# A change to a kernel

A Trainium2 kernel in raw Bass. Each change is traced through the code before it is run; then its result is given, and at the end why.

## The inputs

From the reference program:

~~~python
kernel_name = 'mk_decoder_postln_d4_seqx_r8_9a095b'
~~~

The reference program's inputs, by name, type and shape:

~~~text
x: float32 [16, 128, 128]
ctx_1024: float32 [16, 128, 128]
mask_BxSxS2_ik1: int32 [16, 128, 128]
mask_BxS2_if1: int32 [16, 128]
L0_attn_W_ih: float32 [80, 128]
L0_attn_W_hh: float32 [80, 20]
L0_attn_b_ih: float32 [80]
L0_attn_b_hh: float32 [80]
L0_attn_W_mu: float32 [3, 20]
L0_attn_b_mu: float32 [3]
L0_attn_W_sig: float32 [1, 20]
L0_attn_b_sig: float32 [1]
L0_xattn_Wq: float32 [128, 128]
L0_xattn_bq: float32 [128]
L0_xattn_Wk: float32 [128, 128]
L0_xattn_bk: float32 [128]
L0_xattn_Wv: float32 [128, 128]
L0_xattn_bv: float32 [128]
L0_xattn_Wo: float32 [128, 128]
L0_xattn_bo: float32 [128]
L0_ffn_g_info: float32 [12, 2, 128]
L0_ffn_W_qkv: float32 [128, 384]
L0_ffn_W_proj: float32 [128, 128]
L0_ffn_b_proj: float32 [128]
L1_attn_Wqkv: float32 [384, 128]
L1_attn_bqkv: float32 [384]
L1_attn_Wout: float32 [128, 128]
L1_attn_bout: float32 [128]
L1_attn_gamma: float32 [128]
L1_attn_beta: float32 [128]
L1_xattn_Wq: float32 [128, 128]
L1_xattn_bq: float32 [128]
L1_xattn_Wk: float32 [128, 128]
L1_xattn_bk: float32 [128]
L1_xattn_Wv: float32 [128, 128]
L1_xattn_bv: float32 [128]
L1_ffn_ln1_g: float32 [128]
L1_ffn_ln1_b: float32 [128]
L1_ffn_w1: float32 [512, 128]
L1_ffn_b1: float32 [512]
L1_ffn_ln2_g: float32 [512]
L1_ffn_ln2_b: float32 [512]
L1_ffn_w2: float32 [128, 512]
L1_ffn_b2: float32 [128]
L2_attn_q_w1: float32 [128, 512]
L2_attn_q_b1: float32 [512]
L2_attn_q_w2: float32 [512, 128]
L2_attn_q_b2: float32 [128]
L2_attn_k_w1: float32 [128, 512]
L2_attn_k_b1: float32 [512]
L2_attn_k_w2: float32 [512, 128]
L2_attn_k_b2: float32 [128]
L2_attn_v_w1: float32 [128, 512]
L2_attn_v_b1: float32 [512]
L2_attn_v_w2: float32 [512, 128]
L2_attn_v_b2: float32 [128]
L2_attn_proj_w: float32 [128, 128]
L2_attn_proj_b: float32 [128]
L2_xattn_Wq: float32 [128, 128]
L2_xattn_bq: float32 [128]
L2_xattn_Wk: float32 [128, 128]
L2_xattn_bk: float32 [128]
L2_xattn_Wv: float32 [128, 128]
L2_xattn_bv: float32 [128]
L2_xattn_Wo: float32 [128, 128]
L2_xattn_bo: float32 [128]
L2_ffn_ln1_g: float32 [128]
L2_ffn_ln1_b: float32 [128]
L2_ffn_w1: float32 [512, 128]
L2_ffn_b1: float32 [512]
L2_ffn_ln2_g: float32 [512]
L2_ffn_ln2_b: float32 [512]
L2_ffn_w2: float32 [128, 512]
L2_ffn_b2: float32 [128]
L3_attn_Wq: float32 [128, 128]
L3_attn_bq: float32 [128]
L3_attn_Wk: float32 [128, 8]
L3_attn_bk: float32 [8]
L3_attn_Wv: float32 [128, 8]
L3_attn_bv: float32 [8]
L3_attn_Wo: float32 [128, 128]
L3_attn_bo: float32 [128]
L3_xattn_ln_m_g: float32 [128]
L3_xattn_ln_m_b: float32 [128]
L3_xattn_ln_l_g: float32 [128]
L3_xattn_ln_l_b: float32 [128]
L3_xattn_Wq: float32 [128, 1024]
L3_xattn_Wkv: float32 [128, 2048]
L3_xattn_Wout: float32 [1024, 128]
L3_ffn_Wg: float32 [8, 128]
L3_ffn_W1: float32 [8, 512, 128]
L3_ffn_b1: float32 [8, 512]
L3_ffn_Wo: float32 [128, 256]
L3_ffn_bo: float32 [128]
~~~

## The kernel

This version passes the check below. Parts that the changes do not touch are left out, as marked.

~~~python
import math
from contextlib import ExitStack
import numpy as np
import concourse.bass as bass
from concourse import mybir
F32 = mybir.dt.float32
BF16 = mybir.dt.bfloat16
I32 = mybir.dt.int32
ACT = mybir.ActivationFunctionType
ALU = mybir.AluOpType
AXX = mybir.AxisListType.X
BATCH, TOK, DIM, HEADS = 16, 128, 128, 16
HD = DIM // HEADS
PAD = 32
GROUPS = HEADS * PAD // 128
# ... lines 16 to 18 left out
EXPERTS, XH, XD = 8, 16, 64
LN_EPS = 1e-5
# ... lines 21 to 23 left out
SCALE = 1.0 / math.sqrt(HD)
(S_LSTM, S_X0, S_SIM, S_REG, S_LIN, S_X1, S_FF1, S_MLP, S_SELF2, S_X2, S_FF2, S_MQA, S_LAT, S_GATE,
 S_MOE) = range(15)
def nth(run, i, s, each=1, part=None):
    part = each if part is None else part
    return i * (2 * each) + ((run * BATCH + s) * each + part)
class Columns:
    def __init__(self, *sizes):
        self.at, end = {}, 0
# ... lines 33 to 36 left out
    def __call__(self, name, of=0, width=None):
# ... lines 38 to 53 left out
CONST = Columns(("ident", 128), ("rel", 128), ("tri", 128), ("triT", 128), ("causal", 128),
# ... lines 55 to 57 left out
VAUG = slice(0, 512)
ARENA = 11200
ATT = Columns(("kept", 512), ("x", 128), ("c", 128), ("xcT", 128), ("qT", 128), ("kT", 128),
              ("wide", 512), ("P", 2048), ("PT", 2048), ("O", 128), ("OnT", 128), ("r", 128),
              ("m", 16), ("rec", 16), ("stats", 8), ("mv", 4), ("rstd", 1), ("m2", 4),
              ("regq", REG_ROWS))
QKV_KEPT = ATT.size
assert QKV_KEPT + PAIRS * 384 <= ARENA
MLP_SEQS = 4
MLP_GROUPS = BATCH // MLP_SEQS
# ... lines 68 to 70 left out
LAT = Columns(("n", 256), ("nT", 256), ("qT", 1024), ("kT", 2048),
# ... lines 72 to 87 left out
def decoder(nc, x_tok, x_T, ctx_tok, ctx_T, mask, mask_row, w_early, w_late, w_rest, bias, cols, rows,
            const, out, last=S_MOE):
    ctx = ExitStack()
    with ctx:
        def sb(name, shape, dt=F32):
            return ctx.enter_context(nc.sbuf_tensor(name, shape, dt))
        def sem(name):
            return ctx.enter_context(nc.semaphore(name))
        x_all = sb("x_all", [128, BATCH, DIM])
        xT_all = sb("xT_all", [128, BATCH, TOK])
        ctx_all = xT_all
        ctxT_all = sb("ctxT_all", [128, BATCH, TOK])
        maskadd = sb("maskadd", [128, BATCH, TOK], BF16)
# ... lines 101 to 107 left out
        C = sb("C", [128, CONST.size])
        arena = [sb(f"arena{s}", [128, ARENA]) for s in range(2)]
        ident_b = sb("ident_b", [128, 128], BF16)
        causal_b = sb("causal_b", [128, 128], BF16)
        ones_b = sb("ones_b", [128, 128], BF16)
# ... lines 113 to 115 left out
        small = sb("small", [128, 112])
        bcols = sb("bcols", [128, COLS.size])
        gates = sb("gates", [LSTM_H, 5, BATCH])
        prod = sb("prod", [LSTM_H, 2, BATCH])
        hid = [sb(f"hid{k}", [128, BATCH]) for k in range(2)]
        mu_cols = sb("mu_cols", [128, 4, BATCH])
# ... lines 122 to 128 stand in the diff
        mrow = sb("mrow", [128, BATCH, TOK], BF16)
        ps = [[ctx.enter_context(nc.psum_tensor(f"ps{s}_{k}", [128, 512], F32)) for k in range(4)]
              for s in range(2)]
        ident = C[:, CONST("ident")]
        def cst(name):
            return C[:, CONST(name)]
        def heads(ap, h=4):
            return ap.rearrange("p (h k) -> p h k", h=h)
# ... lines 137 to 145 left out
        seq_done = sem("seq_done")
# ... lines 147 to 167 left out
        staged = sem("staged")
        xT_ps = sem("xT_ps")
        xT_sb = sem("xT_sb")
        y_ps = sem("y_ps")
        var_ok = sem("var_ok")
        rstd_ok = sem("rstd_ok")
        qkv_ps = sem("qkv_ps")
        qk_sb = sem("qk_sb")
        wide_ok = sem("wide_ok")
        v_sb = sem("v_sb")
        s_ps = sem("s_ps")
# ... lines 179 to 181 left out
        pT_sb = sem("pT_sb")
        oT_ps = sem("oT_ps")
        oT_sb = sem("oT_sb")
        o_ps = sem("o_ps")
        o_sb = sem("o_sb")
# ... lines 187 to 198 stand in the diff
        sim_mid = sem("sim_mid")
        sim_pool = sem("sim_pool")
        sim_rows = sem("sim_rows")
# ... lines 202 to 236 left out
        f_var = sem("f_var")
# ... lines 238 to 250 left out
        g_in = sem("g_in")
# ... lines 252 to 256 left out
        mlp_out = sem("mlp_out")
        mlp_kept = sem("mlp_kept")
# ... lines 259 to 291 left out
        def v_(s, cols, name, of=0, width=None):
            return arena[s][:, cols(name, of, width)]
        def add_bias(out_ap, name, of=0, width=None, stop=True):
            return nc.tensor.matmul(out_ap, ones_b[:, :], bias3[:, BIAS(name, of, width)],
                                    start=False, stop=stop, skip_group_check=True)
        def stage_x(pool, sub, cols, with_ctx=None, i=None):
# ... lines 298 to 305 left out
        def rstd(pool, wait_sem, done_sem, run, i, s, cols, n=1, d=0):
            pool.wait_ge(wait_sem, nth(run, i, s + d))
            nc.gpsimd.tensor_tensor(v_(s, cols, "rstd", 0, n), v_(s, cols, "mv", 1, 2 * n - 1)[:, ::2] if n > 1
                                    else v_(s, cols, "mv", 1, 1),
                                    cst("minushalf")[:, 0:n], ALU.pow).then_inc(done_sem, 1)
        def stats(dve, s, cols, src, width=128, at=0):
            nc.vector.bn_stats(v_(s, cols, "stats", 0, 6), src)
            dve.drain()
            nc.vector.bn_aggr(v_(s, cols, "mv", at, 2), v_(s, cols, "stats", 0, 6))
            dve.drain()
            mv = v_(s, cols, "mv", at + 1, 1)
            return nc.vector.tensor_scalar(mv, mv, LN_EPS, None, ALU.add)
        def norm(dve, s, cols, dst, src, at=0):
            return nc.vector.tensor_scalar(dst, src, v_(s, cols, "mv", 2 * at, 1),
                                           v_(s, cols, "rstd", at, 1), ALU.subtract, ALU.mult)
        def norm_affine(dve, s, cols, dst, src, gamma, beta, at=0):
            nc.vector.scalar_tensor_tensor(dst, src, v_(s, cols, "mv", 2 * at, 1), R[:, ROWS(gamma)],
                                           ALU.subtract, ALU.mult)
            dve.drain()
            return nc.vector.scalar_tensor_tensor(dst, dst, v_(s, cols, "rstd", at, 1), R[:, ROWS(beta)],
                                                  ALU.mult, ALU.add)
        def stage_ahead(pool, sub, cols):
            def stage(i, d):
# ... lines 329 to 341 left out
        def tail_stats(dve, run, i, s, cols, y, x=None):
            dve.wait_ge(y_ps, nth(run, i, s))
            nc.vector.tensor_tensor(v_(s, cols, "r"), y, v_(s, cols, "x") if x is None else x, ALU.add)
            dve.drain()
            stats(dve, s, cols, v_(s, cols, "r")).then_inc(var_ok, 1)
        def tail_norm(dve, run, i, s, cols):
            dve.wait_ge(rstd_ok, nth(run, i, s))
            norm(dve, s, cols, x_of(i, s), v_(s, cols, "r")).then_inc(seq_done, 1)
        def transpose_x(pe, sub, i, s, cols, src="x", bank=0):
            pe.wait_ge(staged, nth(staged_run[sub], i, s))
# ... lines 352 to 359 stand in the diff
            front(0, 0)
            with eng.Fori(0, PAIRS - 1) as i:
                body(i, True)
            body(PAIRS - 1, False)
        def x_at(src, i, n):
            return src[:, bass.ds(i * 2 + n, 1), :].rearrange("p a d -> p (a d)")
        def widen(eng, s, dst, src):
            of = WIDE_Q if dst == "P" else 0
            return eng.tensor_tensor(heads(v_(s, ATT, dst, of, 512)),
                                     v_(s, ATT, src).unsqueeze(1).broadcast_to([128, 4, 128]),
                                     cst("tilemask").unsqueeze(2).broadcast_to([128, 4, 128]),
                                     ALU.mult)
        def att_pool(pool, sub, kind):
            a = att_run[sub]
            def stage(i, d):
# ... lines 375 to 411 left out
        def att_pe(pe, sub, kind, W, name, bias_name, mask_kind, out_w=384, out_name=None):
            out_name = out_name or name
            xt, a = xt_run.get(sub), att_run[sub]
            def front_x(i, d):
                if kind != "kept":
                    for s in range(2):
                        pe.wait_ge(staged, nth(staged_run[sub], i, s + d))
                        nc.tensor.transpose(ps[s][2][:, 0:128], v_(s, ATT, "x"), ident).then_inc(xT_ps, 1)
# ... lines 420 to 454 left out
                        mm = nc.tensor.matmul(ps[s][t][:, :], v_(s, ATT, "kT" if kind == "linear" else "qT")[rows, :],
                                              v_(s, ATT, "wide", 0, 512)[rows, :], start=True,
                                              stop=mask_kind is None, skip_group_check=True)
# ... lines 458 to 511 left out
                    nc.tensor.transpose(ps[s][1][:, 0:128], v_(s, ATT, "O"), ident).then_inc(on_ps, 1)
# ... lines 513 to 517 left out
                    nc.tensor.matmul(yb, v_(s, ATT, "OnT"), W[:, name_cols(out_name, out_w, 128)],
                                     start=True, stop=False, skip_group_check=True)
# ... lines 520 to 532 left out
            def front_x(i, d):
                if kind != "kept":
                    for s in range(2):
                        act.wait_ge(xT_ps, nth(xt, i, s + d))
                        nc.scalar.copy(v_(s, ATT, "xcT", 0, 128), ps[s][2][:, 0:128]).then_inc(xT_sb, 1)
# ... lines 538 to 593 left out
        def qkT_of(s):
            a = ATT.at["qT"][0]
            return arena[s][:, a:a + 256]
        def att_dve(dve, sub, kind):
# ... lines 598 to 602 left out
                        nc.vector.tensor_scalar(v_(s, ATT, "P", 0, 256), ps[s][3][:, 0:256], 0.0, None,
                                                ALU.min).then_inc(lin_min, 1)
# ... lines 605 to 617 left out
                        nc.vector.scalar_tensor_tensor(qk, ps[s][3][:, 0:256], 0.0, v_(s, ATT, "P", 0, 256),
                                                       ALU.max, ALU.add)
# ... lines 620 to 624 left out
            def body(i, ahead):
# ... lines 626 to 629 left out
                            nc.vector.tensor_tensor(heads(v_(s, ATT, "PT", 512 * t, 512)), heads(ps[s][t][:, :]),
                                                    cst("triT").unsqueeze(1).broadcast_to([128, 4, 128]),
                                                    ALU.mult).then_inc(pT_sb, 1)
# ... lines 633 to 645 left out
                            nc.vector.tensor_tensor(heads(v_(s, ATT, "P", 512 * t, 512)), heads(ps[s][t][:, :]),
                                                    m[:, 4 * t:4 * t + 4].unsqueeze(2).broadcast_to([128, 4, 128]),
                                                    ALU.subtract).then_inc(s_sub, 1)
                if sub == S_REG:
                    reg_dve(dve, i)
                for s in range(2):
# ... lines 652 to 664 left out
                    O = v_(s, ATT, "O").rearrange("p (h d) -> p h d", d=HD)
# ... lines 666 to 669 left out
                        nc.vector.tensor_tensor(v_(s, ATT, "O"), v_(s, ATT, "O"), ps[s][3][:, 0:128],
                                                ALU.add).then_inc(o_sb, 1)
# ... lines 672 to 686 left out
                if kind == "linear":
                    for s in range(2):
# ... lines 689 to 694 left out
                        stats(dve, s, ATT, r).then_inc(var_ok, 1)
# ... lines 696 to 701 left out
        def in_turn(eng, step, last):
            step(0, 0, before=False)
            step(0, 1)
            with eng.Fori(1, PAIRS - 1) as i:
                step(i, 0)
                step(i, 1)
# ... lines 708 to 1001 stand in the diff
        mid_run = {S_LSTM: 0, S_LAT: 1}
        tail_run = {S_LSTM: 0, S_X0: 1, S_REG: 2, S_X1: 3, S_SELF2: 4, S_X2: 5,
                    S_MQA: 6, S_LAT: 7, S_MOE: 8}
        def name_cols(name, of=0, width=None):
            c = W_EARLY if name in W_EARLY.at else W_REST if name in W_REST.at else W_LATE
            return c(name, of, width)
        def reg_dve_q(dve, i, a):
            for s in range(2):
                dve.wait_ge(qk_sb, nth(a, i, s))
# ... lines 1011 to 1025 left out
                nc.tensor.transpose(ps[s][3][:, 0:REG_ROWS], v_(s, ATT, "P", 0, 128)[0:REG_ROWS, :],
                                    ident[0:REG_ROWS, 0:REG_ROWS]).then_inc(reg_T, 1)
        def reg_output(pe, i):
            for s in range(2):
                pe.wait_ge(reg_Tsb, nth(0, i, s))
                va = arena[s][:, VAUG].rearrange("p (h d) -> p h d", h=HEADS)
                nc.tensor.matmul(ps[s][2][0:REG_ROWS, 0:128], v_(s, ATT, "P", 128, REG_ROWS), va[:, :, 0:HD],
                                 start=True, stop=True, skip_group_check=True).then_inc(reg_o, 1)
# ... lines 1034 to 1063 left out
                nc.vector.tensor_tensor(v_(s, ATT, "P", 256, 128)[0:REG_ROWS, :], ps[s][2][0:REG_ROWS, 0:128],
                                        cst("blockmask")[0:REG_ROWS, :], ALU.mult).then_inc(reg_om, 1)
# ... lines 1066 to 1093 left out
        def W_of(name, of=0, width=None):
# ... lines 1095 to 1109 left out
        def start_dve(dve):
# ... lines 1111 to 1127 left out
            nc.vector.tensor_copy(mid, b)
            dve.drain()
            nc.vector.tensor_tensor(lo, b, mid, ALU.subtract).then_inc(bias_cut, 1)
# ... lines 1131 to 1136 stand in the diff
            nc.vector.tensor_scalar(hh[:, 0:60], hh[:, 0:60], 0.25, None, ALU.mult)
            nc.vector.tensor_scalar(hh[:, 60:80], hh[:, 60:80], 0.5, None, ALU.mult)
            nc.vector.tensor_scalar(ms, ms, 0.5, None, ALU.mult)
            dve.drain()
            dve.sem_inc(const_b, 1)
# ... lines 1142 to 1166 left out
        def start_pool(pool):
# ... lines 1168 to 1173 left out
            step = 14
# ... lines 1175 to 1188 left out
            nc.gpsimd.tensor_tensor(small[:, 32:48], small[:, 16:32], cst("minushalf"), ALU.pow)
# ... lines 1190 to 1218 left out
        STEPS, HALF = 16, 8
# ... lines 1220 to 1351 left out
            nc.vector.tensor_tensor(scan_t[:, 2, :], scan_t[:, 2, :], cst("step")[0:BATCH, :], ALU.mult)
# ... lines 1353 to 1413 left out
                    nc.tensor.transpose(ps[s][0][:, 0:128], v_(s, ATT, "P", 128, 128), ident).then_inc(pos_T, 1)
# ... lines 1415 to 1417 left out
                    nc.tensor.matmul(ps[s][1][:, 0:128], v_(s, ATT, "PT", 0, 128), v_(s, ATT, "x"),
                                     start=True, stop=True).then_inc(y_ps, 1)
# ... lines 1420 to 1423 left out
                    nc.vector.tensor_tensor(v_(s, ATT, "P", 128, 128), v_(s, ATT, "P", 0, 128), cst("tri"),
                                            ALU.mult).then_inc(pos_masked, 1)
# ... lines 1426 to 1447 left out
        def sim_sp(sp):
            sp.wait_ge(sim_mid, 5)
            sp.wait_ge(sim_pool, 1)
            for side in range(2):
                for r in range(2):
                    q = 32 * side + 16 * r
                    sp.dma_start(pos_rows[r:r + 1, side, :, :], pos64T[q:q + 16, :]).then_inc(rows_in, 16)
        def sim_pe(pe):
            with pe.Fori(0, PAIRS) as i:
                for s in range(2):
                    transpose_x(pe, S_SIM, i, s, ATT)
                for s in range(2):
                    pe.wait_ge(xT_sb, nth(xt_run[S_SIM], i, s))
                    pe.wait_ge(seq_done, nth(S_SIM, i, s))
                    nc.tensor.matmul(ps[s][1][:, 0:128], v_(s, ATT, "xcT", 0, 128), WA[:, W_EARLY("reg", 0, 128)],
                                     start=True, stop=True).then_inc(sim_q, 1)
            pe.wait_ge(sim_mid, 1)
            nc.tensor.transpose(ps[0][0][0:16, 0:128], small[:, 48:64], ident).then_inc(sim_rows, 1)
            pe.wait_ge(sim_mid, 2)
            nc.tensor.transpose(ps[0][1][0:2, 0:16], small[0:16, 64:66], ident[0:16, 0:16]).then_inc(sim_rows, 1)
# ... lines 1468 to 1470 left out
            nc.tensor.transpose(ps[0][3][0:64, 0:128], pos64[:, :, :].rearrange("p a b -> p (a b)"), ident).then_inc(sim_rows, 1)
# ... lines 1472 to 1576 left out
            def front_x(i, d):
                for s in range(2):
                    pe.wait_ge(staged, nth(staged_run[S_X1], i, s + d))
                    nc.tensor.transpose(ps[s][2][:, 0:128], v_(s, ATT, "x"), ident).then_inc(xT_ps, 1)
# ... lines 1581 to 1616 left out
            def front_x(i, d):
                for s in range(2):
                    act.wait_ge(xT_ps, nth(xt_run[S_X1], i, s + d))
                    nc.scalar.copy(v_(s, ATT, "xcT", 0, 128), ps[s][2][:, 0:128]).then_inc(xT_sb, 1)
            def front_qkv(i, d):
                for s in range(2):
                    act.wait_ge(w_qk, nth(0, i, s + d))
                    nc.scalar.copy(v_(s, ATT, "wide", 0, 384), ps[s][1][:, 0:384]).then_inc(w_qk_sb, 1)
# ... lines 1625 to 1729 left out
        def ff1_dve(dve):
            for k in f1_steps():
# ... lines 1732 to 1767 left out
                nc.vector.tensor_scalar(v, v, LN_EPS, None, ALU.add).then_inc(f_var, 1)
        F2_X, F2_H, F2_IN, F2_N, F2_R, F2_OUT = 3, 2, 1, 1, 2, 3
        f2_beta = ps[1][3]
        def f2_(n, name, of=0, width=None):
            c = FF2(name, of, width)
            return arena[n % 2][:, QKV_KEPT + c.start:QKV_KEPT + c.stop]
        def f2_steps():
            return range(-F2_X, BATCH + F2_OUT)
        def f2_count(k):
# ... lines 1777 to 1784 stand in the diff
                    taken = 1 if k < 0 else 2 if k < F2_R else 3
                    pool.wait_ge(f_var, LIN_STEPS + F1_STEPS + f2_count(k))
                    nc.gpsimd.tensor_tensor(f2_(k, "rstd", 0, taken), f2_(k, "mv", 1, 2 * taken - 1)[:, ::2],
                                            cst("minushalf")[:, 0:taken], ALU.pow).then_inc(f_rstd, 1)
                if has(k):
                    pool.wait_ge(g_mid, k + 1)
                    nc.gpsimd.tensor_tensor(f2_(k, "n"), f2_(k, "n"), R[:, ROWS("ff2_g2")], ALU.mult).then_inc(g_gain, 1)
                    pool.wait_ge(seq_done, ready(S_FF2, k))
                    nc.gpsimd.tensor_tensor(f2_(k, "xb"), x_all[:, k, :], R[:, ROWS("ff2_down")], ALU.add).then_inc(f_xb, 1)
# ... lines 1794 to 1957 left out
            def rows(t):
                return slice(32 * t, 32 * t + 32)
# ... lines 1960 to 2008 left out
            def output(n):
                pe.wait_ge(lin_on_sb, n + 1)
                nc.tensor.matmul(x_bank[:, 128:256], lin_(n, "OnT"), W_of("lin", 384, 128), start=True, stop=False,
                                 skip_group_check=True)
                add_bias(x_bank[:, 128:256], "lin", 384, 128).then_inc(f_y, 1)
# ... lines 2014 to 2197 left out
        XSCALE = 1.0 / math.sqrt(XD)
# ... lines 2199 to 2364 left out
            def last(i, s):
                pe.wait_ge(l_yread, nth(0, i, s - 2))
                output(i, s)
# ... lines 2368 to 2393 left out
            def turned(i, s, u):
                for x in range(2):
                    act.wait_ge(l_T, nth(0, i, s, 8, 2 * u + x + 1))
                    nc.scalar.copy(PT_of(s, u, x), score_bank(u, x)[:, :]).then_inc(l_Tsb, 1)
            def output(i, s, d, hf):
                z = (s + d) % 2
                act.wait_ge(l_o, nth(0, i, s + d, 2, hf + 1))
                nc.scalar.copy(v_(z, LAT, "O", 512 * hf, 512), half_bank(2 * hf)[:, :]).then_inc(l_osb, 1)
# ... lines 2402 to 2418 left out
            def last(i, s):
                output(i, s, -1, 1)
# ... lines 2421 to 2435 left out
            def normed(i, s, d):
                z = (s + d) % 2
                dve.wait_ge(mid_rstd, nth(mid_run[S_LAT], i, s + d))
                norm(dve, z, LAT, v_(z, LAT, "n", 0, 128), x_at(ctx_all, i, s + d), 0)
                norm(dve, z, LAT, v_(z, LAT, "n", 128, 128), x_at(x_all, i, s + d), 1).then_inc(h_sb, 1)
# ... lines 2441 to 2467 left out
            def added(i, s):
                z = (s + 1) % 2
                r = v_(z, LAT, "r")
                dve.wait_ge(y_ps, nth(tail_run[S_LAT], i, s - 1))
                nc.vector.tensor_tensor(r, chunk_bank("y")[:, 0:128], x_at(x_all, i, s - 1), ALU.add).then_inc(l_yread, 1)
# ... lines 2473 to 2476 left out
            def finish(i, s):
                z = (s + 1) % 2
                dve.wait_ge(rstd_ok, nth(tail_run[S_LAT], i, s - 1))
                norm(dve, z, LAT, x_at(x_all, i, s - 1), v_(z, LAT, "r")).then_inc(seq_done, 1)
# ... lines 2481 to 2519 left out
            def last(i, s):
                added(i, s)
                tail(s)
                finish(i, s)
# ... lines 2524 to 2904 left out
    def turned(w):
        h = w.reshape(*w.shape[:-1], -1, HD)
        return np.concatenate([h[..., 2:4], h[..., 0:2], h[..., 4:]], -1).reshape(w.shape)
# ... lines 2908 to 2960 left out
~~~

## The check

Each version is built for the chip and then run in the instruction-level simulator with its race detector on. The run must end, and the outputs must be finite and agree with the reference within bounds. A version can fail by a data race, a semaphore race, a deadlock, NaN or inf, wrong values, a read of memory that it has not written, or a refusal by the build. The simulator fills memory that was never written with NaN and refuses most reads of bytes that still belong to an earlier tile. The race detector takes semaphore waits and drains, with what follows from them, as order. Queue order serves between TensorE's matmuls and transposes, except in the row-tile case below; on another engine it does not order a compute instruction's write after an earlier compute instruction's read, whatever the distance. It also counts as data races, when nothing orders them, two engines on one PSUM bank and 32-partition quadrant, reads included; two matmuls from different row tiles of one tiling mode into one bank and quadrant; and two Pool instructions in which different Q7 cores both read or both write the same 16 partitions, the cores being counted from each operand's start partition. A wait on an engine's compute instruction covers its earlier compute instructions. Most reads of SBUF or PSUM bytes last written under another tensor's name are refused, padding included.

## Change 1, to the kernel above

~~~diff
--- before.py
+++ after.py
@@ -122,7 +122,8 @@
         pos_rows = xT_all[:, :, :].rearrange("p b t -> p (b t)").bitcast(BF16).rearrange(
             "p (a b t) -> p a b t", a=2, b=BATCH)
         m_cols = [sb(f"m_cols{s}", [128, 128], BF16) for s in range(2)]
-        m_mask = [sb(f"m_mask{s}", [128, TOK], BF16) for s in range(2)]
+        m_rows = [sb(f"m_rows{s}", [128, 128], BF16) for s in range(2)]
+        pick_b = sb("pick_b", [128, 4, 128], BF16)
         pos_q = [arena[s][:, QKV_KEPT + 1024:QKV_KEPT + 1088].bitcast(BF16) for s in range(2)]
         comb = sb("comb", [128, BATCH, EXPERTS])
         comb_sum = sb("comb_sum", [128, BATCH])
@@ -187,12 +188,10 @@
         on_ps = sem("on_ps")
         on_sb = sem("on_sb")
         q_wide = sem("q_wide")
-        s_max = sem("s_max")
         m_cut = sem("m_cut")
         mT_ps = sem("mT_ps")
-        m_fold = sem("m_fold")
+        mT_sb = sem("mT_sb")
         sT_ps = sem("sT_ps")
-        mask_sb = sem("mask_sb")
         y_read = sem("y_read")
         sim_q = sem("sim_q")
         sim_sb = sem("sim_sb")
@@ -352,8 +351,8 @@
             nc.tensor.transpose(ps[s][bank][:, 0:128], v_(s, cols, src), ident).then_inc(xT_ps, 1)
         ORDER = (1, 2, 3, 0)
         BIASED = (1, 3)
-        WIDE_Q, OT, FOLD, TURN = 0, 512, 1024, 1280
-        T_ORDER = (2, 3, 0, 1)
+        WIDE_Q, OT, TURN = 0, 512, 1280
+        T_ORDER = (2, 0, 3, 1)
         def ready(sub, b):
             return BATCH * (sub - 1) + b + 3
         def pairs(eng, front, body):
@@ -708,294 +707,295 @@
             step(PAIRS - 1, 0, ahead=False)
             step(PAIRS - 1, 1, ahead=False, after=False)
             last(PAIRS - 1, 2)
+        def has(n):
+            return 0 <= n < BATCH
+        def att_steps():
+            return range(-2, BATCH + 2)
+        def of_run(run, n, each=1, part=None):
+            return (run * BATCH + n) * each + (each if part is None else part)
+        def own_heads(s):
+            return arena[s][:, VAUG].rearrange("p (h d) -> p h d", h=HEADS)
+        def kept_of(n, m):
+            at = QKV_KEPT + 384 * (n // 2) + 128 * m
+            return arena[n % 2][:, at:at + 128]
         def satt_pool(pool, sub, kind):
-            a, st = att_run[sub], st_run[sub]
-            def stage(i, s, d):
-                if d == 0:
-                    pool.wait_ge(seq_done, nth(sub, i, s))
-                elif kind == "cross":
-                    pool.wait_ge(qkv_ps, nth(qkv_run[sub], i, s, 2, 2))
-                elif kind == "self":
-                    pool.wait_ge(xT_ps, nth(xt_run[sub], i, s))
-                if kind == "cross":
-                    nc.gpsimd.tensor_copy(v_(s, ATT, "c"), x_at(ctxT_all, i, s + d))
-                if kind != "kept":
-                    nc.gpsimd.tensor_copy(v_(s, ATT, "x"), x_at(x_all, i, s + d))
-                    pool.drain()
-                pool.sem_inc(staged, 1)
-            def wides(i, s, d):
-                z = (s + d) % 2
-                pool.wait_ge(qk_sb, nth(a, i, s + d))
-                widen(nc.gpsimd, z, "P", "qT").then_inc(q_wide, 1)
-                if sub == S_X0:
-                    nc.gpsimd.tensor_copy(m_mask[z][:, :], x_at(maskadd, i, s + d)).then_inc(mask_sb, 1)
-            def finish(i, s):
-                rstd(pool, var_ok, rstd_ok, tail_run[sub], i, (s + 1) % 2, ATT, 1, s - 1 - (s + 1) % 2)
-            def step(i, s, before=True, after=True, ahead=True):
-                if after:
-                    wides(i, s, 1)
-                if ahead:
-                    stage(i, s, 2)
-                if before:
-                    finish(i, s)
-            for s in range(2):
-                stage(0, s, 0)
-            wides(0, 0, 0)
-            in_turn(pool, step, finish)
+            st = st_run[sub]
+            def wides(n):
+                if kind == "kept":
+                    if n == 0:
+                        pool.wait_ge(mlp_out, 3 * MLP_GROUPS)
+                    pool.wait_ge(mlp_kept, 3 * (n // MLP_SEQS) + 1)
+                    if n > 1:
+                        pool.wait_ge(oT_ps, of_run(att_run[sub], n - 2))
+                    src = kept_of(n, 0)
+                else:
+                    pool.wait_ge(qk_sb, of_run(qk_run[sub], n))
+                    src = v_(n % 2, ATT, "qT")
+                nc.gpsimd.tensor_tensor(heads(v_(n % 2, ATT, "P", WIDE_Q, 512)),
+                                        src.unsqueeze(1).broadcast_to([128, 4, 128]),
+                                        cst("tilemask").unsqueeze(2).broadcast_to([128, 4, 128]),
+                                        ALU.mult).then_inc(q_wide, 1)
+            def finish(n):
+                pool.wait_ge(var_ok, of_run(tail_run[sub], n))
+                nc.gpsimd.tensor_tensor(v_(n % 2, ATT, "rstd"), v_(n % 2, ATT, "mv", 1, 1), cst("minushalf")[:, 0:1],
+                                        ALU.pow).then_inc(rstd_ok, 1)
+            for k in att_steps():
+                if sub == S_MQA and has(k + 1):
+                    wides(k + 1)
+                if has(k - 2):
+                    finish(k - 2)
+                if sub != S_MQA and has(k + 2):
+                    wides(k + 2)
         def satt_pe(pe, sub, kind, W, name, bias_name, mask_kind, out_w=384, out_name=None):
             out_name = out_name or name
-            xt, a, st = xt_run.get(sub), att_run[sub], st_run[sub]
-            def front_x(i, s, d):
+            a, st = att_run[sub], st_run[sub]
+            def rows(t):
+                return slice(32 * t, 32 * t + 32)
+            def keys_of(n):
+                return kept_of(n, 1) if kind == "kept" else v_(n % 2, ATT, "kT")
+            def entered(n):
+                if sub == S_X0:
+                    pe.wait_ge(var_ok, of_run(tail_run[S_LSTM], BATCH - 2 + n))
+                elif sub == S_MQA and n == 0:
+                    pe.wait_ge(g_in, BATCH)
+            def front_x(n):
                 if kind == "kept":
                     return
-                pe.wait_ge(staged, nth(staged_run[sub], i, s + d))
-                nc.tensor.transpose(ps[s][0][:, 0:128], v_(s, ATT, "x"), ident).then_inc(xT_ps, 1)
-            def front_qkv(i, s, d):
+                pe.wait_ge(seq_done, ready(sub, n))
+                if n < 2:
+                    entered(n)
+                nc.tensor.transpose(ps[n % 2][0][:, 0:128], x_all[:, n, :], ident).then_inc(xT_ps, 1)
+            def front_qk(n):
                 if kind == "kept":
                     return
-                pe.wait_ge(xT_sb, nth(xt, i, s + d))
-                xT = v_(s, ATT, "xcT")
-                cT = v_(s, ATT, "c") if kind == "cross" else xT
-                parts = [(name, 0, xT), (name, 128, cT)]
+                pe.wait_ge(xT_sb, of_run(xt_run[sub], n))
+                xT = v_(n % 2, ATT, "xcT")
+                parts = [(name, 0, xT), (name, 128, ctxT_all[:, n, :] if kind == "cross" else xT)]
                 if sub == S_MQA:
                     parts += [("mqa_turned", 0, xT), ("mqa_turned", 128, xT)]
-                for n, (w, of, src) in enumerate(parts):
-                    o = ps[s][1][:, 128 * n:128 * n + 128]
+                for m, (w, of, src) in enumerate(parts):
+                    o = ps[n % 2][1][:, 128 * m:128 * m + 128]
                     nc.tensor.matmul(o, W[:, name_cols(w, of, 128)], src, start=True, stop=False,
                                      skip_group_check=True)
                     mm = nc.tensor.matmul(o, bias3[:, BIAS(w, of, 128)], ones_b[:, :], start=False, stop=True,
                                           skip_group_check=True)
                 mm.then_inc(qkv_ps, 1)
-                o = ps[s][0][:, 128:256]
-                nc.tensor.matmul(o, cT, W[:, name_cols(name, 256, 128)], start=True, stop=False,
-                                 skip_group_check=True)
+            def front_v(n):
+                if kind == "kept":
+                    return
+                o = ps[n % 2][0][:, 128:256]
+                nc.tensor.matmul(o, ctxT_all[:, n, :] if kind == "cross" else v_(n % 2, ATT, "xcT"),
+                                 W[:, name_cols(name, 256, 128)], start=True, stop=False, skip_group_check=True)
                 add_bias(o, bias_name, 256, 128).then_inc(qkv_ps, 1)
-            def rows(t):
-                return slice(32 * t, 32 * t + 32)
-            def scores(i, s, d):
-                z = (s + d) % 2
-                pe.wait_ge(q_wide, nth(st, i, s + d))
-                pe.wait_ge(v_sb, nth(a, i, s + d))
-                if not (isinstance(i, int) and 2 * i + s + d < 2):
-                    pe.wait_ge(y_read, nth(st, i, s + d - 2))
+            def scores(n):
+                z = n % 2
+                pe.wait_ge(q_wide, of_run(st, n))
+                if kind == "kept":
+                    pe.wait_ge(mlp_kept, 3 * (n // MLP_SEQS) + 2)
+                    if n == 1:
+                        pe.wait_ge(mlp_kept, 3 * MLP_GROUPS)
+                else:
+                    pe.wait_ge(v_sb, of_run(a, n))
+                if n == 0:
+                    if sub == S_X2:
+                        pe.wait_ge(y_read, of_run(st_run[S_SELF2], BATCH - 1))
+                elif n == 1:
+                    if sub == S_MQA:
+                        pe.wait_ge(f_var, LIN_STEPS + F1_STEPS + f2_count(BATCH + F2_R - 1))
+                if n > 1:
+                    pe.wait_ge(o_sb, of_run(a, n - 2))
+                if n > 2:
+                    pe.wait_ge(y_read, of_run(st, n - 3))
                 for j in range(4):
                     for t in ORDER:
                         mm = nc.tensor.matmul(ps[z][t][:, 128 * j:128 * j + 128],
                                               v_(z, ATT, "P", WIDE_Q + 128 * j, 128)[rows(t), :],
-                                              v_(z, ATT, "kT")[rows(t), :], start=j == 0,
+                                              keys_of(n)[rows(t), :], start=j == 0,
                                               stop=mask_kind is None, skip_group_check=True)
                         if mask_kind is None and j == 3:
                             mm.then_inc(s_ps, 1)
                 if mask_kind is not None:
                     for t in ORDER:
-                        r = (maskadd[:, bass.ds(i * 2 + (s + d), 1), :].broadcast_to([128, 4, 128])
+                        r = (maskadd[:, n:n + 1, :].broadcast_to([128, 4, 128])
                              if mask_kind == "full" else causal_b[:, :].unsqueeze(1).broadcast_to([128, 4, 128]))
                         nc.tensor.matmul(heads(ps[z][t][:, :]), ident_b[:, :], r, start=False, stop=True,
                                          skip_group_check=True).then_inc(s_ps, 1)
-            def scores_T(s, t):
-                nc.tensor.matmul(ps[s][t][:, :], v_(s, ATT, "kT")[rows(t), :],
-                                 v_(s, ATT, "P", WIDE_Q, 512)[rows(t), :], start=True, stop=False,
-                                 skip_group_check=True)
-            def mask_T(s, t):
-                l = causal_b[:, :] if mask_kind == "causal" else m_mask[s][:, :]
-                return nc.tensor.matmul(heads(ps[s][t][:, :]), l,
-                                        ident_b[:, :].unsqueeze(1).broadcast_to([128, 4, 128]), start=False,
-                                        stop=False, skip_group_check=True)
-            def fold_T(s, t):
-                fold = v_(s, ATT, "P", FOLD, 256).bitcast(BF16)
-                return nc.tensor.matmul(ps[s][t][:, :], ones_b[rows(t), :], fold[rows(t), :], start=False, stop=True,
-                                        skip_group_check=True)
-            def turned(i, s):
-                z = (s + 1) % 2
-                pe.wait_ge(o_sb, nth(a, i, s - 1))
-                nc.tensor.transpose(ps[z][3][:, 0:128], v_(z, ATT, "O"), ident).then_inc(on_ps, 1)
-            def output(i, s):
-                z = (s + 1) % 2
-                pe.wait_ge(on_sb, nth(a, i, s - 1))
-                y = ps[z][3][:, 128:256]
-                nc.tensor.matmul(y, v_(z, ATT, "OnT"), W[:, name_cols(out_name, out_w, 128)], start=True, stop=False,
-                                 skip_group_check=True)
-                mm = add_bias(y, bias_name, 384, 128) if bias_name else add_bias(y, "self2_out")
-                mm.then_inc(y_ps, 1)
-            def step(i, s, before=True, after=True, ahead=True):
-                z = (s + 1) % 2
-                pe.wait_ge(s_max, nth(st, i, s))
+            def maxima_T(n):
+                pe.wait_ge(m_cut, of_run(st, n))
+                nc.tensor.matmul(ps[(n + 1) % 2][2][:, 0:128], m_cols[n % 2][:, :], ident_b[:, :], start=True,
+                                 stop=True, skip_group_check=True).then_inc(mT_ps, 1)
+            def scores_T(n):
+                s = n % 2
                 for t in T_ORDER:
-                    scores_T(s, t)
-                pe.wait_ge(m_cut, nth(st, i, s))
-                nc.tensor.matmul(ps[z][2][:, 0:128], m_cols[s][:, :], ident_b[:, :], start=True,
-                                 stop=True, skip_group_check=True).then_inc(mT_ps, 1)
-                if before:
-                    turned(i, s)
-                if mask_kind == "full":
-                    pe.wait_ge(mask_sb, nth(0, i, s))
+                    nc.tensor.matmul(ps[s][t][:, :], keys_of(n)[rows(t), :], v_(s, ATT, "P", WIDE_Q, 512)[rows(t), :],
+                                     start=True, stop=False, skip_group_check=True)
                 if mask_kind is not None:
+                    l = causal_b[:, :] if mask_kind == "causal" else maskadd[:, n, :]
                     for t in T_ORDER:
-                        mask_T(s, t)
-                if before:
-                    output(i, s)
-                pe.wait_ge(m_fold, nth(st, i, s))
-                for t in T_ORDER:
-                    fold_T(s, t).then_inc(sT_ps, 1)
-                if after:
-                    scores(i, s, 1)
-                va = arena[s][:, VAUG].rearrange("p (h d) -> p h d", h=HEADS)
-                for n, t in enumerate(T_ORDER):
-                    pe.wait_ge(pT_sb, nth(a, i, s, GROUPS, n + 1))
+                        nc.tensor.matmul(heads(ps[s][t][:, :]), l,
+                                         ident_b[:, :].unsqueeze(1).broadcast_to([128, 4, 128]), start=False,
+                                         stop=False, skip_group_check=True)
+            def fold_T(n, banks):
+                s = n % 2
+                pe.wait_ge(mT_sb, of_run(st, n))
+                for j in range(4):
+                    for t in banks:
+                        mm = nc.tensor.matmul(ps[s][t][:, 128 * j:128 * j + 128], pick_b[rows(t), j, :],
+                                              m_rows[s][rows(t), :], start=False, stop=True, skip_group_check=True)
+                        if j == 3:
+                            mm.then_inc(sT_ps, 1)
+            def values(n, banks):
+                s = n % 2
+                va = own_heads(s)
+                for t in banks:
+                    if t == T_ORDER[0]:
+                        pe.wait_ge(v_sb, of_run(a, n))
+                    pe.wait_ge(pT_sb, of_run(a, n, GROUPS, T_ORDER.index(t) + 1))
                     for j in range(4):
                         mm = nc.tensor.matmul(ps[s][2][PAD * j:PAD * (j + 1), t * 128:(t + 1) * 128],
                                               va[:, 4 * t + j, :], v_(s, ATT, "PT", 128 * (4 * t + j), 128),
                                               start=True, stop=True, skip_group_check=True)
-                mm.then_inc(oT_ps, 1)
-                if ahead:
-                    front_x(i, s, 2)
-                pe.wait_ge(oT_sb, nth(a, i, s))
+                if banks == T_ORDER[2:]:
+                    mm.then_inc(oT_ps, 1)
+            def heads_T(n):
+                s = n % 2
+                pe.wait_ge(oT_sb, of_run(a, n))
                 for t in range(GROUPS):
                     mm = nc.tensor.transpose(ps[s][3][:, t * 128:(t + 1) * 128],
                                              v_(s, ATT, "P", OT + 128 * t, 128), ident)
                 mm.then_inc(o_ps, 1)
-                if ahead:
-                    front_qkv(i, s, 2)
-            def last(i, s):
-                turned(i, s)
-                output(i, s)
-            for s in range(2):
-                front_x(0, s, 0)
-            for s in range(2):
-                front_qkv(0, s, 0)
-            scores(0, 0, 0)
-            in_turn(pe, step, last)
+            def turned(n):
+                pe.wait_ge(o_sb, of_run(a, n))
+                nc.tensor.transpose(ps[(n + 1) % 2][0][:, 256:384], v_(n % 2, ATT, "O"), ident).then_inc(on_ps, 1)
+            def output(n):
+                pe.wait_ge(on_sb, of_run(a, n))
+                y = ps[(n + 1) % 2][0][:, 384:512]
+                nc.tensor.matmul(y, v_(n % 2, ATT, "OnT"), W[:, name_cols(out_name, out_w, 128)], start=True, stop=False,
+                                 skip_group_check=True)
+                mm = add_bias(y, bias_name, 384, 128) if bias_name else add_bias(y, "self2_out")
+                mm.then_inc(y_ps, 1)
+            early = T_ORDER if sub == S_MQA else T_ORDER[:2]
+            for k in att_steps():
+                if has(k):
+                    maxima_T(k)
+                    scores_T(k)
+                    fold_T(k, early)
+                if has(k + 1):
+                    scores(k + 1)
+                if has(k):
+                    if len(early) < GROUPS:
+                        fold_T(k, T_ORDER[2:])
+                    values(k, T_ORDER[:2])
+                if has(k - 1):
+                    if k == BATCH:
+                        pe.wait_ge(y_read, of_run(st, k - 3))
+                    turned(k - 1)
+                if has(k + 2):
+                    front_x(k + 2)
+                if has(k):
+                    values(k, T_ORDER[2:])
+                if has(k + 2):
+                    front_qk(k + 2)
+                if has(k):
+                    heads_T(k)
+                if has(k + 2):
+                    front_v(k + 2)
+                if has(k - 1):
+                    output(k - 1)
         def satt_act(act, sub, kind):
-            xt, a, st = xt_run.get(sub), att_run[sub], st_run[sub]
-            def front_x(i, s, d):
-                if kind != "kept":
-                    act.wait_ge(xT_ps, nth(xt, i, s + d))
+            a, st = att_run[sub], st_run[sub]
+            for k in att_steps():
+                s, n = k % 2, k + 2
+                if has(k):
+                    act.wait_ge(mT_ps, of_run(st, k))
+                    nc.scalar.copy(m_rows[s][:, :], ps[(k + 1) % 2][2][:, 0:128]).then_inc(mT_sb, 1)
+                    for m, t in enumerate(T_ORDER):
+                        act.wait_ge(sT_ps, of_run(st, k, GROUPS, m + 1))
+                        nc.scalar.activation(v_(s, ATT, "PT", 512 * t, 512), ps[s][t][:, :], ACT.Exp,
+                                             scale=SCALE).then_inc(pT_sb, 1)
+                if has(k - 1):
+                    act.wait_ge(on_ps, of_run(a, k - 1))
+                    nc.scalar.copy(v_((k - 1) % 2, ATT, "OnT"), ps[s][0][:, 256:384]).then_inc(on_sb, 1)
+                if has(n) and kind != "kept":
+                    act.wait_ge(xT_ps, of_run(xt_run[sub], n))
                     nc.scalar.copy(v_(s, ATT, "xcT"), ps[s][0][:, 0:128]).then_inc(xT_sb, 1)
-            def front_qkv(i, s, d):
-                va = arena[s][:, VAUG].rearrange("p (h d) -> p h d", h=HEADS)
-                if kind == "kept":
-                    act.wait_ge(staged, nth(staged_run[sub], i, s + d))
-                    kept = arena[s][:, bass.ds(i * 384 + (QKV_KEPT + 192 * d), 384)]
-                    nc.scalar.copy(qkT_of(s), kept[:, 0:256]).then_inc(qk_sb, 1)
-                    v = kept[:, 256:384]
-                else:
-                    if sub != S_MQA:
-                        act.wait_ge(qkv_ps, nth(qkv_run[sub], i, s + d, 2, 1))
-                        nc.scalar.copy(qkT_of(s), ps[s][1][:, 0:256]).then_inc(qk_sb, 1)
-                    act.wait_ge(qkv_ps, nth(qkv_run[sub], i, s + d, 2, 2))
-                    v = ps[s][0][:, 128:256]
-                nc.scalar.copy(va[:, :, 0:HD], v.rearrange("p (h d) -> p h d", h=HEADS)).then_inc(v_sb, 1)
-            def turned(i, s):
-                z = (s + 1) % 2
-                act.wait_ge(on_ps, nth(a, i, s - 1))
-                nc.scalar.copy(v_(z, ATT, "OnT"), ps[z][3][:, 0:128]).then_inc(on_sb, 1)
-            def step(i, s, before=True, after=True, ahead=True):
-                if before:
-                    turned(i, s)
-                for n, t in enumerate(T_ORDER):
-                    act.wait_ge(sT_ps, nth(st, i, s, GROUPS, n + 1))
-                    nc.scalar.activation(v_(s, ATT, "PT", 512 * t, 512), ps[s][t][:, :], ACT.Exp,
-                                         scale=SCALE).then_inc(pT_sb, 1)
-                act.wait_ge(oT_ps, nth(a, i, s))
-                nc.scalar.copy(v_(s, ATT, "P", OT, 512), ps[s][2][:, :]).then_inc(oT_sb, 1)
-                if ahead:
-                    front_x(i, s, 2)
-                    front_qkv(i, s, 2)
-            for s in range(2):
-                front_x(0, s, 0)
-            for s in range(2):
-                front_qkv(0, s, 0)
-            in_turn(act, step, turned)
+                if has(k):
+                    act.wait_ge(oT_ps, of_run(a, k))
+                    nc.scalar.copy(v_(s, ATT, "P", OT, 512), ps[s][2][:, :]).then_inc(oT_sb, 1)
+                if has(n):
+                    if kind == "kept":
+                        act.wait_ge(mlp_kept, 3 * (n // MLP_SEQS) + 3)
+                        v = kept_of(n, 2)
+                    else:
+                        if sub != S_MQA:
+                            act.wait_ge(qkv_ps, of_run(qkv_run[sub], n, 2, 1))
+                            nc.scalar.copy(qkT_of(s), ps[s][1][:, 0:256]).then_inc(qk_sb, 1)
+                        act.wait_ge(qkv_ps, of_run(qkv_run[sub], n, 2, 2))
+                        v = ps[s][0][:, 128:256]
+                    nc.scalar.copy(own_heads(s)[:, :, 0:HD], v.rearrange("p (h d) -> p h d", h=HEADS)).then_inc(v_sb, 1)
         def satt_dve(dve, sub, kind):
             a, st = att_run[sub], st_run[sub]
-            def rope(i, s, d):
-                z = (s + d) % 2
-                dve.wait_ge(qkv_ps, nth(qkv_run[sub], i, s + d, 2, 1))
+            def rope(n):
+                z = n % 2
+                dve.wait_ge(qkv_ps, of_run(qkv_run[sub], n, 2, 1))
                 qk, turn = qkT_of(z), v_(z, ATT, "P", TURN, 256)
                 for dst, at, table in ((qk, 0, "cos"), (turn, 256, "sin")):
                     nc.vector.tensor_tensor(heads(dst, 2), heads(ps[z][1][:, at:at + 256], 2),
                                             cst(table).unsqueeze(1).broadcast_to([128, 2, 128]), ALU.mult)
                 dve.drain()
                 nc.vector.tensor_tensor(qk, qk, turn, ALU.add).then_inc(qk_sb, 1)
-            def maxima(i, s, d, of, to):
-                z = (s + d) % 2
-                for n in range(of, to):
-                    t = ORDER[n]
-                    dve.wait_ge(s_ps, nth(a, i, s + d, GROUPS, n + 1))
-                    red = nc.vector.tensor_reduce(v_(z, ATT, "m", 4 * t, 4), heads(ps[z][t][:, :]), AXX, ALU.max)
-                if to == GROUPS:
-                    red.then_inc(s_max, 1)
-            def cut_up(s):
-                m = heads(v_(s, ATT, "m"))
-                cut = m_cols[s][:, :].rearrange("p (t c) -> p t c", c=PAD)
+            def maxima(n, of, to):
+                z = n % 2
+                for m in range(of, to):
+                    t = ORDER[m]
+                    dve.wait_ge(s_ps, of_run(a, n, GROUPS, m + 1))
+                    nc.vector.tensor_reduce(v_(z, ATT, "m", 4 * t, 4), heads(ps[z][t][:, :]), AXX, ALU.max)
+            def cut_up(n):
+                m = heads(v_(n % 2, ATT, "m"))
+                cut = m_cols[n % 2][:, :].rearrange("p (t c) -> p t c", c=PAD)
                 dve.drain()
                 nc.vector.tensor_copy(cut[:, :, 0:4], m)
                 dve.drain()
                 nc.vector.tensor_tensor(cut[:, :, 4:8], m, cut[:, :, 0:4], ALU.subtract).then_inc(m_cut, 1)
-            def divided(i, s):
-                z = (s + 1) % 2
-                dve.wait_ge(o_ps, nth(a, i, s - 1))
+            def divided(n):
+                z = n % 2
+                dve.wait_ge(o_ps, of_run(a, n))
                 o = ps[z][3][:, :].rearrange("p (h d) -> p h d", d=PAD)
                 rec = v_(z, ATT, "rec")
                 nc.vector.reciprocal(rec, o[:, :, HD:HD + 1].rearrange("p h d -> p (h d)"))
                 dve.drain()
                 nc.vector.tensor_tensor(v_(z, ATT, "O").rearrange("p (h d) -> p h d", d=HD), o[:, :, 0:HD],
                                         rec.unsqueeze(2).broadcast_to([128, HEADS, HD]), ALU.mult).then_inc(o_sb, 1)
-            def added(i, s):
-                z = (s + 1) % 2
-                r = v_(z, ATT, "r")
-                dve.wait_ge(y_ps, nth(tail_run[sub], i, s - 1))
-                nc.vector.tensor_tensor(r, ps[z][3][:, 128:256], x_at(x_all, i, s - 1), ALU.add).then_inc(y_read, 1)
+            def added(n):
+                r = v_(n % 2, ATT, "r")
+                dve.wait_ge(y_ps, of_run(tail_run[sub], n))
+                nc.vector.tensor_tensor(r, ps[(n + 1) % 2][0][:, 384:512], x_all[:, n, :], ALU.add).then_inc(y_read, 1)
                 dve.drain()
-                nc.vector.bn_stats(v_(z, ATT, "stats", 0, 6), r)
-            def moments(s):
-                z = (s + 1) % 2
-                dve.drain()
-                nc.vector.bn_aggr(v_(z, ATT, "mv", 0, 2), v_(z, ATT, "stats", 0, 6))
-                dve.drain()
-                mv = v_(z, ATT, "mv", 1, 1)
-                nc.vector.tensor_scalar(mv, mv, LN_EPS, None, ALU.add).then_inc(var_ok, 1)
-            def normed(i, s, d):
-                z = (s + d) % 2
-                dve.wait_ge(rstd_ok, nth(tail_run[sub], i, s + d))
-                norm(dve, z, ATT, x_at(x_all, i, s + d), v_(z, ATT, "r")).then_inc(seq_done, 1)
-            def step(i, s, before=True, after=True, ahead=True):
-                cut_up(s)
-                if before:
-                    divided(i, s)
-                if sub == S_MQA and after:
-                    rope(i, s, 1)
-                dve.wait_ge(mT_ps, nth(st, i, s))
-                nc.vector.tensor_tensor(heads(v_(s, ATT, "P", FOLD, 256).bitcast(BF16)),
-                                        ps[(s + 1) % 2][2][:, 0:128].unsqueeze(1).broadcast_to([128, 4, 128]),
-                                        cst("foldmask").unsqueeze(2).broadcast_to([128, 4, 128]),
-                                        ALU.mult).then_inc(m_fold, 1)
-                if before and not (isinstance(i, int) and 2 * i + s < 2):
-                    normed(i, s, -2)
-                if before:
-                    added(i, s)
-                if after:
-                    maxima(i, s, 1, 0, 2)
-                if before:
-                    moments(s)
-                if after:
-                    maxima(i, s, 1, 2, 4)
-            def last(i, s):
-                divided(i, s)
-                normed(i, s, -2)
-                added(i, s)
-                moments(s)
-                normed(i, s, -1)
-            if sub == S_MQA:
-                rope(0, 0, 0)
-            maxima(0, 0, 0, 0, 4)
-            in_turn(dve, step, last)
+                stats(dve, n % 2, ATT, r).then_inc(var_ok, 1)
+            def normed(n):
+                dve.wait_ge(rstd_ok, of_run(tail_run[sub], n))
+                norm(dve, n % 2, ATT, x_all[:, n, :], v_(n % 2, ATT, "r")).then_inc(seq_done, 1)
+            for k in att_steps():
+                if has(k):
+                    cut_up(k)
+                if sub == S_MQA and has(k + 1):
+                    rope(k + 1)
+                if has(k - 1):
+                    divided(k - 1)
+                if has(k - 2):
+                    added(k - 2)
+                if has(k + 1):
+                    maxima(k + 1, 0, 2)
+                if has(k - 2):
+                    normed(k - 2)
+                if has(k + 1):
+                    maxima(k + 1, 2, 4)
         xt_run = {S_X0: 0, S_SIM: 1, S_REG: 2, S_X1: 3, S_X2: 4, S_MQA: 5,
                   S_LAT: 6, S_GATE: 7, S_MOE: 8}
-        staged_run = {S_LSTM: 0, S_X0: 1, S_SIM: 2, S_REG: 3, S_X1: 4, S_SELF2: 5, S_X2: 6,
-                      S_MQA: 7, S_GATE: 8, S_MOE: 9}
+        staged_run = {S_LSTM: 0, S_SIM: 1, S_REG: 2, S_X1: 3, S_GATE: 4, S_MOE: 5}
         att_run = {S_X0: 0, S_REG: 1, S_SELF2: 2, S_X2: 3, S_MQA: 4}
         qkv_run = {S_X0: 0, S_REG: 1, S_X2: 2, S_MQA: 3}
+        qk_run = {S_X0: 0, S_REG: 1, S_X2: 2, S_MQA: 3}
         soft_run = {S_REG: 0}
         wide_run = {S_REG: 0}
         st_run = {S_X0: 0, S_SELF2: 1, S_X2: 2, S_MQA: 3}
@@ -1131,6 +1131,7 @@
             dve.wait_ge(first_in, 16 * loads_first)
             nc.vector.tensor_copy(ident_b[:, :], ident)
             nc.vector.tensor_copy(causal_b[:, :], cst("causal"))
+            nc.vector.tensor_copy(pick_b[:, :, :], cst("foldmask").unsqueeze(2).broadcast_to([128, 4, 128]))
             nc.vector.tensor_copy(negrow_b[:, :], ident[:, 1:2].broadcast_to([128, REG_ROWS]))
             ih, hh, ms = W_of("ih"), W_of("hh"), W_of("musig")
             nc.vector.tensor_scalar(ih[:, 0:60], ih[:, 0:60], 0.5, None, ALU.mult)
@@ -1777,8 +1778,6 @@
             return k + F2_X + 1
         def f2_scales(k):
             return k + F2_H + 1
-        def has(n):
-            return 0 <= n < BATCH
         def ff2_pool(pool):
             for k in f2_steps():
                 if k < BATCH + F2_R:
~~~

### Trace

1. The hunks.
- Buffers: `m_mask` goes; `m_rows[s]` [128,128] bf16 and `pick_b` [128,4,128] bf16 come.
- Semaphores: `s_max`, `m_fold`, `mask_sb` go; `mT_sb` comes.
- `FOLD` goes; `T_ORDER` becomes (2,0,3,1).
- `satt_*` are unrolled over k = -2..17. Staging is removed, and PE reads `x_all`, `ctxT_all` and `kept_of` directly. `turned` and `output` move to `ps[(n+1)%2][0]`, columns 256:384 and 384:512.
- `staged_run` is renumbered; `qk_run` is new.
- `pick_b` is filled in `start_dve`.
- `has` moves up.

2. Counts. `staged` now comes from LSTM, SIM, REG, X1, GATE, MOE: runs 0..5. `qk_sb` loses the kept run: X0, REG, X2, MQA, if no unprinted stage increments it. REG uses `att_run` 1, equal to `qk_run` 1. `v_sb` stays at 16 per run in all kinds. `nth(sub,i,s)` with n=2i+s is 16·sub+n+1, and `ready` is 16(sub-1)+n+3. The offset of 2 points to two unprinted starting increments; those lines are left out. With that offset, `ready(sub,n)` means sequence n of the previous sublayer is finished.

3. PE order in step k: maxima_T(k), scores_T(k), fold early, scores(k+1), fold late, values(2,0), turned(k-1), front_x(k+2), values(3,1), front_qk(k+2), heads_T(k), front_v(k+2), output(k-1). Let s=k%2, z=1-s.

4. Does scores_T(k) overwrite `ps[s][*]` before DVE's maxima(k) read them, now that `s_max` is gone? maxima_T(k) waits on `m_cut`(k), which `cut_up(k)` raises after all four reduces on DVE. Closed by that wait.

5. maxima_T(k) writes `ps[z][2]`. Its last reader is ACT's OT copy of k-1, and heads_T(k-1) waited on `oT_sb`(k-1). scores(k+1) then overwrites `ps[z][2]`, which ACT reads into `m_rows`; the early fold_T(k) waited on `mT_sb`(k) first. At k=-1 there is no maxima_T. At k=0, `ps[1][2]` has only earlier-sublayer users. At k=15, `ps[0][2]` is covered by `oT_sb`(14).

6. Other banks under scores(k+1), `ps[z]`:
- Bank 3 holds heads_T(k-1), read by divided(k-1); `o_sb`(n-2) covers it.
- Bank 1 holds front_qk(k+1); `q_wide` follows `qk_sb`.
- Bank 0 holds V(k+1), covered by `v_sb`, and y(k-2) in `ps[(k-1)%2][0]`, covered by `y_read`(n-3). turned(k-2) there was read by ACT, and output(k-2) waited on `on_sb`.

No cycle arises: added(k-2) in DVE step k needs y_ps(k-2) from PE step k-1, and divided(k-1) needs o_ps(k-1), also from step k-1.

7. `ps[s][0]` in step k. Exp of bank 0 is second in `T_ORDER`, and values(k,(2,0)) waits on `pT_sb` part 2 before turned(k-1) writes 256:384. front_x(k+2) then writes 0:128 of the same bank with only `seq_done` waited on. Meanwhile ACT does `act.wait_ge(on_ps, ...)` and copies `ps[s][0][:, 256:384]`. Is that read ordered with the PE transpose into 0:128? The check counts two engines on one bank and quadrant as a race, and the Trainium skill, "PSUM — Partial Sum Buffer", says different addresses in one bank and quadrant still collide. This needs tracing.

8. Take k=1 with kind not kept. PE runs turned(0), which raises `on_ps`, into `ps[1][0][:,256:384]`. Then comes front_x(3): `pe.wait_ge(seq_done, ready(sub, 3))`, with no `entered` since n≥2, and a transpose into `ps[1][0][:,0:128]`. ACT in step 1 does the m_rows copy and four exps, waits on `on_ps`(0), copies 256:384 and raises `on_sb`, and only afterwards waits on `xT_ps`(3).
- Is the ACT copy before the transpose? PE waits on `on_sb`(0) only in output(0), at the end of the step. `ready(sub,3)` was met in the previous sublayer, so it carries nothing about this copy.
- Is the copy after the transpose? ACT's waits before the copy are `mT_ps`(1), `sT_ps`(1, parts 1-4) and `on_ps`(0). All come from PE instructions that precede front_x(3) in program order: the late fold comes before values, which comes before turned. A wait covers the instruction's earlier ones, not later ones.

So the ACT read of `ps[1][0]` on all 128 partitions and the PE write into the same bank have no order either way. That is a PSUM bank race, first at k=1 in S_X0, and again for every k up to 13 in X0, X2 and MQA.

9. Is the bank right? `turned(n)` writes `ps[(n + 1) % 2][0]`; with n=k-1 that is `ps[k%2][0]`. `front_x(n)` writes `ps[n % 2][0]`; with n=k+2 that is also `ps[k%2][0]`. ACT reads `ps[s][0][:, 256:384]` with s=k%2. All three agree. In the old code turned used bank 3 of the other side, so this sharing is new. Could `seq_done` carry this sublayer's progress? If the offset of 2 were absent, `ready(sub,3)` would be sequence 5 of the previous sublayer, still earlier than this copy.

10. Later in the same bank. front_v(k+2) writes 128:256 after front_qk waited on `xT_sb`(k+2), which covers the OnT and xcT copies on ACT. Next, output(k-1) writes 384:512 straight after front_v raises `qkv_ps` part 2, while ACT reads `ps[s][0][:, 128:256]` on that signal. output waits only on `on_sb`(k-1), which precedes the V copy on ACT. That is a second unordered pair in the same bank. A third is DVE's added(k-1) reading 384:512 after `y_ps` against the same ACT V copy. DVE's waits before it include `s_ps`(k+1) and `o_ps`(k), and scores(k+1) waited on `v_sb`(k+1), not (k+2).

11. front_qk(k+2) writes `ps[s][1]` after values(3,1) waited on `pT_sb` part 4. heads_T writes bank 3 after the same wait. Both close.

12. Row tiles. fold_T writes bank t from rows(t), so each row tile has its own bank. Values: out[key, 128j+q] sums `pick_b[r,j]`·`m_rows[r,q]` over the 32 rows, the same product as the old fold. `m_rows` is fully written by the ACT copy. `pick_b` is written in `start_dve` before the drain and `const_b`. The shape of `foldmask` is left out, but the broadcast matches the old use.

13. The deadlock check at the start: Pool wides(0) at k=-2 needs `qk_sb`(0), which ACT raises at k=-2 after front_qk(0). scores(0) at k=-1 needs `v_sb`(0) from ACT step -2. Pool finish(k-2) precedes wides(k+2), and `var_ok`(k-2) comes from DVE step k, which needs only PE step k-1. No cycle shows in the printed lines. The entry waits on `mlp_kept`, `g_in` and `f_var` depend on lines that are left out.

14. Weighing. Step 8 gives an unordered PE write against an ACT read on `ps[k%2][0]`, missing by the waits on every schedule and met in the first attention sublayer at k=1. Step 10 adds two more pairs in that bank. No build refusal or earlier hang is visible. The forecast is a data race.

Verdict before the run: it fails with a data race (chance of passing: 7 in 100).

### Result

The version failed with a data race.

~~~text
PsumBankConflict: PSUM bank conflict (core 0): Activation READ(ps1_0) and the earlier PE WRITE(ps1_0) both use PSUM bank 4, partitions 0-31, and nothing orders them: the earlier instruction is PE instruction #1037 and engine Activation is only synchronized with PE instructions through #1036.
Prior Instruction I-2645 :  PE Matmult wait:S[seq_done]>=6 out=[dt.float32@ps1_0_set:[[512, 128], [1, 128]]] in=[dt.float32@C_set:[[1386, 128], [1, 128]], dt.float32@x_all_set+384:[[2048, 128], [1, 128]]] start_tensor_calc=True stop_tensor_calc=True is_transpose=True tile_size=(128, 128) tile_position=(0, 0)  update:S[xT_ps]++1
Current Instruction I-12180 : ACT TensorCopy wait:S[on_ps]>=1 out=[dt.float32@arena0_set+5888:[[11200, 128], [1, 128]]] in=[dt.float32@ps1_0_set+256:[[512, 128], [1, 128]]]  update:S[on_sb]++1
~~~

## Trying a fix

Step 8 found it: `seq_done>=6` and `x_all_set+384` identify `front_x(3)`, PE #1037; `on_ps>=1` is ACT's copy for sequence 0 from `ps1_0_set+256`, synchronized only through #1036. The repair must order that pair, step 10's pairs, and `S_X2`'s first transpose against the last `y` read.

~~~diff
--- before.py
+++ after.py
@@ -757,4 +757,6 @@
                 if sub == S_X0:
                     pe.wait_ge(var_ok, of_run(tail_run[S_LSTM], BATCH - 2 + n))
+                elif sub == S_X2 and n == 0:
+                    pe.wait_ge(y_read, of_run(st_run[S_SELF2], BATCH - 1))
                 elif sub == S_MQA and n == 0:
                     pe.wait_ge(g_in, BATCH)
@@ -797,8 +799,5 @@
                 else:
                     pe.wait_ge(v_sb, of_run(a, n))
-                if n == 0:
-                    if sub == S_X2:
-                        pe.wait_ge(y_read, of_run(st_run[S_SELF2], BATCH - 1))
-                elif n == 1:
+                if n == 1:
                     if sub == S_MQA:
                         pe.wait_ge(f_var, LIN_STEPS + F1_STEPS + f2_count(BATCH + F2_R - 1))
@@ -870,4 +869,6 @@
             def output(n):
                 pe.wait_ge(on_sb, of_run(a, n))
+                if kind != "kept" and has(n + 3):
+                    pe.wait_ge(v_sb, of_run(a, n + 3))
                 y = ps[(n + 1) % 2][0][:, 384:512]
                 nc.tensor.matmul(y, v_(n % 2, ATT, "OnT"), W[:, name_cols(out_name, out_w, 128)], start=True, stop=False,
@@ -887,10 +888,10 @@
                         fold_T(k, T_ORDER[2:])
                     values(k, T_ORDER[:2])
+                if has(k + 2):
+                    front_x(k + 2)
                 if has(k - 1):
                     if k == BATCH:
                         pe.wait_ge(y_read, of_run(st, k - 3))
                     turned(k - 1)
-                if has(k + 2):
-                    front_x(k + 2)
                 if has(k):
                     values(k, T_ORDER[2:])
~~~

With `front_x` ahead of `turned`, ACT's `on_ps` wait covers both writes, and `xT_sb` guards the next write. The `v_sb` wait puts ACT's V copy before `output`, and through `y_ps` before `added`. The earlier `y_read` wait guards `S_X2`'s entry. All awaited increments precede in program order, so no cycle appears. Left-out handovers into `S_FF2`, `S_MQA` and `S_LAT` remain the risk; passing is more likely than not. Chance of passing: 69 in 100.

The patched version passed the check.

The pass, from the simulator alone and not from a chip, bears out the cause and the combined patch, which cures the fault; no hunk was tested alone. All hunks of the change stay in substance. That `S_X2` enters straight from `S_SELF2` rests on left-out lines, though the printed `y_read` wait suggests it. That the entries into `S_SIM`, `S_FF2`, `S_MQA` and `S_LAT` are ordered with the last reads before them rests on left-out lines too.

## Why change 1 failed

The deciding rule comes from the check: two engines on one PSUM bank and quadrant need an order, even on different columns. Before the change `turned` and `output` used bank 3 and `front_x` and V bank 0, so separate banks protected these lines. On a chip the harm comes when accesses overlap: the Trainium skill, "PSUM — Partial Sum Buffer", states that this raises `PSUM_COLLISION` and mostly gives the reader wrong data.

The trace in hindsight. Step 8 decided it, and step 9 confirmed the bank indices.

Step 10's two further pairs were not reported in the failing run, which stopped at the first conflict. The patched version orders both through the `v_sb` wait in `output`. The trace did not look at the entry into `S_X2`, where the first transpose preceded the `y_read` wait in `scores(0)`; the patched version moves that wait ahead of the transpose.

Step 2 (the `seq_done` offset of 2, the run counts), step 5 (earlier users of `ps[1][2]` at k=0), step 12 (`foldmask` shape) and step 13 (entry waits) rested on left-out lines. The pass of the patched version shows no fault from them. Step 13 is stated for every attention sublayer, but its order holds for `S_X0` and `S_X2` alone. In `S_MQA`, Pool runs `wides(0)` at k=-1, DVE's `rope(0)` raises `qk_sb`, and `wides(k + 1)` precedes `finish(k - 2)`. In `S_SELF2`, `wides(0)` waits on `mlp_out` and `mlp_kept`, and `scores(0)` waits on `mlp_kept` in place of `v_sb`.

To carry over. When a change packs several results into column ranges of one PSUM bank, list every TensorE write and every ScalarE or VectorE read or write of that bank in step order, across the entry into the next stage too. Check that each access is ordered with every other engine's access to the same bank and quadrant; for a reader, the write that made its own columns is not enough.
